# Embedding gather, three compressed interaction layers and a top MLP

A Trainium2 kernel in raw Bass, and a series of changes to it. Each change is traced through the code, then its result is given.

The kernel gathers 39 embeddings per row in eight chunks of 128, transposes them on the tensor engine, stores them to `x0_dram` and reloads them per step as shifted tiles and as replicated pair tiles. GpSimd forms the layer-0 products; the vector engine forms the products of layers 1 and 2 in the eight-slot ring `prod`, and for groups in `SPLIT` the scalar engine rounds a high part into `high` while the vector engine leaves the remainder in `low` (for `TAIL`, whose last tile alone is split, in the upper half of `high`). The tensor engine accumulates each layer in its own PSUM bank `z_ps[l]`, and the scalar engine reads it in `relus` to feed the next layer and the direct sums. Two prologue steps run layers 0 and 1 ahead; each later body runs layers 0, 2 and 1, and the last two bodies run layer 2 alone. Counting semaphores such as `s_prod`, `s_used`, `s_hi`, `s_lo`, `s_d` and `s_sum2` order the engines, and a small MLP on the summed outputs ends the kernel.

## The inputs

The reference program's inputs, by name, type and shape:

~~~text
dense_ctx: float32 [1024, 16]
ids: int32 [1024, 39]
tbl_0: float32 [125000, 16]
tbl_1: float32 [1000, 16]
tbl_2: float32 [1000, 16]
tbl_3: float32 [125000, 16]
tbl_4: float32 [1000, 16]
tbl_5: float32 [125000, 16]
tbl_6: float32 [12500, 16]
tbl_7: float32 [1250, 16]
tbl_8: float32 [1250, 16]
tbl_9: float32 [125000, 16]
tbl_10: float32 [1000, 16]
tbl_11: float32 [1000, 16]
tbl_12: float32 [12500, 16]
tbl_13: float32 [12500, 16]
tbl_14: float32 [12500, 16]
tbl_15: float32 [1000, 16]
tbl_16: float32 [1250, 16]
tbl_17: float32 [125000, 16]
tbl_18: float32 [1000, 16]
tbl_19: float32 [1000, 16]
tbl_20: float32 [125000, 16]
tbl_21: float32 [1000, 16]
tbl_22: float32 [125000, 16]
tbl_23: float32 [1000, 16]
tbl_24: float32 [125000, 16]
tbl_25: float32 [125000, 16]
tbl_26: float32 [12500, 16]
tbl_27: float32 [1000, 16]
tbl_28: float32 [1000, 16]
tbl_29: float32 [125000, 16]
tbl_30: float32 [1000, 16]
tbl_31: float32 [12500, 16]
tbl_32: float32 [1250, 16]
tbl_33: float32 [12500, 16]
tbl_34: float32 [125000, 16]
tbl_35: float32 [12500, 16]
tbl_36: float32 [12500, 16]
tbl_37: float32 [125000, 16]
tbl_38: float32 [125000, 16]
W_top1: float32 [272, 512]
b_top1: float32 [512]
W_top2: float32 [512, 256]
b_top2: float32 [256]
W_top3: float32 [256, 1]
L0_rec_w0: float32 [39, 39, 128]
L0_rec_w1: float32 [39, 64, 128]
L0_rec_w2: float32 [39, 64, 128]
L0_rec_b0: float32 [128]
L0_rec_b1: float32 [128]
L0_rec_b2: float32 [128]
~~~

## The kernel

This version passes the check below.

~~~python
import concourse.bass as bass
from concourse import mybir
FP32 = mybir.dt.float32
FP32R = mybir.dt.float32r
I32 = mybir.dt.int32
ALU = mybir.AluOpType
ACT = mybir.ActivationFunctionType
AX = mybir.AxisListType
B, F, D, S = 1024, 39, 16, 128
HALF = S // 2
CHUNK = 128
CHUNKS = B // CHUNK
QS = 4
SB = CHUNK // QS
N = SB * D
STEPS = CHUNKS * QS
SHIFTS = (F + 1) // 2
SLOTS = S // F
ROWS0 = SLOTS * F
TILES0 = -(-SHIFTS // SLOTS)
LAST0 = (SHIFTS - SLOTS * (TILES0 - 1)) * F
TILES = (F + 1) // 2
LASTT = (F - 2 * (TILES - 1)) * HALF
GT = 2
GROUPS = [(a, a + GT) for a in (*range(0, TILES - 2 * GT, GT), TILES - GT, TILES - 2 * GT)]
NG = len(GROUPS)
TAIL = NG - 2
SPLIT = {1: (0, 2, 3, 5, 6, TAIL), 2: (2, 4, 5, 6, TAIL)}
TWICE = {1: (0, 2, 4, 6), 2: (2, 4, 6)}
POOL_GROUPS = [(0, 4), (4, TILES0)]
G_FIRST = 2 * NG
G_STEP = 2 * NG
K_FIRST = 2 * len(SPLIT[1])
K_STEP = len(SPLIT[1]) + len(SPLIT[2])
GATHERS = 20
PAIRS = (0, 6, 12, TILES)
RELU0_AFTER = 5
RELU2_AFTER = 4
TR_AT = 1
SUM2_AT = 9
SUM01_AT = 6
RING = 8
HRING = 4
J1, J2, DENSE = 512, 256, 16
MN = 512
def rows_of(layer, tile):
    if layer == 0:
        return LAST0 if tile == TILES0 - 1 else ROWS0
    return LASTT if tile == TILES - 1 else S
def is_split(layer, t):
    if layer == 0:
        return False
    g = next(g for g, (a, b) in enumerate(GROUPS) if a <= t < b)
    return g in SPLIT[layer] and (g != TAIL or t == TILES - 1)
def tile_at(layer, t):
    before = [(l, x) for l in range(3) for x in range(TILES if l else TILES0)]
    before = before[:before.index((layer, t))]
    return sum(is_split(*x) == is_split(layer, t) for x in before)
def build(nc, dense, ids, tables, wa, wb, w1, w2, biases, wt1, bt1, wt2, bt2, wt3, ident, out):
    def sb(name, shape, dt=FP32):
        return nc.alloc_sbuf_tensor(name, shape, dt)
    sem = nc.alloc_semaphore
    x0_dram = nc.dram_tensor("x0_scratch", [STEPS, 2 * F, N], FP32).ap()
    ids_all = sb("ids_all", [CHUNK, CHUNKS, F], I32)
    ids_now = sb("ids_now", [CHUNK, F], I32)
    emb = sb("emb", [CHUNK, F * D])
    x0t = sb("x0t", [F, QS, D, SB])
    eye = sb("eye", [128, 128])
    x0_rep = sb("x0_rep", [ROWS0, N])
    x0_shift = sb("x0_shift", [ROWS0, TILES0, N])
    x0_pair = sb("x0_pair", [S, 2, TILES, N])
    direct01 = sb("direct01", [S, 2, N])
    direct2 = sb("direct2", [S, N])
    logit01 = sb("logit01", [S, B])
    logit2 = sb("logit2", [S, B])
    prod_ptr = nc.sbuf_base
    prod = sb("prod", [S, RING, GT, N])
    low = nc.alloc_sbuf_tensor_at("low", [S, RING, GT, N], FP32R, offset=prod_ptr)
    high = sb("high", [S, HRING, GT, N], FP32R)
    kinds = [is_split(l, t) for l in range(3) for t in range(TILES if l else TILES0)]
    n32, nsp = kinds.count(False), kinds.count(True)
    w_32 = sb("w_32", [S, n32, S])
    w_hi = sb("w_hi", [S, nsp, S], FP32R)
    w_lo = sb("w_lo", [S, nsp, S], FP32R)
    bias = sb("bias", [S, 3])
    bias_t1 = sb("bias_t1", [128, J1 // 128])
    bias_t2 = sb("bias_t2", [128, J2 // 128])
    w_t3 = sb("w_t3", [128, J2 // 128])
    stage = prod[:, :, :, :].rearrange("p r g n -> p (r g n)").rearrange("p (t s) -> p t s", s=S)
    STAGE = {0: 0, 1: 2 * TILES0, 2: 2 * TILES0 + TILES}
    even = x0_pair[:, 0, :, :].rearrange("p t n -> p (t n)")
    odd = x0_pair[:, 1, :, :].rearrange("p t n -> p (t n)")
    w_t1 = even[:, 0:3 * J1].rearrange("p (k j) -> p k j", k=3)
    w_t2 = even[:, 3 * J1:3 * J1 + 4 * J2].rearrange("p (k j) -> p k j", k=4)
    dense_t = even[0:DENSE, 3 * J1 + 4 * J2:3 * J1 + 4 * J2 + B]
    y_row = even[0:1, 3 * J1 + 4 * J2 + B:3 * J1 + 4 * J2 + 2 * B]
    dense_in = even[:, 3 * J1 + 4 * J2 + 2 * B:3 * J1 + 4 * J2 + 2 * B + CHUNKS * DENSE].rearrange(
        "p (c f) -> p c f", f=DENSE)
    h1 = odd[:, 0:4 * B].rearrange("p (m b) -> p m b", m=4)
    h2 = odd[:, 4 * B:6 * B].rearrange("p (m b) -> p m b", m=2)
    z_ps = {l: nc.alloc_psum_tensor(f"z{l}_ps", [S, N], FP32) for l in range(3)}
    tr_ps = [nc.alloc_psum_tensor(f"tr{i}_ps", [S, N], FP32) for i in range(2)]
    x_dup = {l: nc.alloc_psum_tensor(f"x{l}_dup", [S, N], FP32) for l in (1, 2)}
    mlp_ps = list(z_ps.values())
    MR = len(mlp_ps)
    s_ids, s_idsc, s_eye, s_dense = sem("ids_loaded"), sem("ids_copied"), sem("eye_loaded"), sem("dense_loaded")
    s_w, s_bias, s_wz = sem("weights_loaded"), sem("biases_loaded"), sem("weights_zeroed")
    s_xz = sem("x0_pads_zeroed")
    s_ws, s_wp = sem("weights_summed"), sem("weights_ready")
    s_emb = sem("emb_gathered")
    s_tr, s_trc, s_scr = sem("transposed"), sem("transposes_copied"), sem("x0_stored")
    s_shift = sem("shifts_loaded")
    s_pair = [[sem(f"pairs_loaded_{p}_{part}") for part in range(len(PAIRS) - 1)] for p in ("even", "odd")]
    s_prod0, s_used0 = sem("layer0_products_ready"), sem("layer0_products_used")
    s_prod, s_used = sem("products_ready"), sem("products_used")
    s_hi, s_lo = sem("high_ready"), sem("low_ready")
    s_z = {l: sem(f"z{l}_ready") for l in range(3)}
    s_x = {1: sem("x1_ready"), 2: sem("x2_ready")}
    s_d = {l: sem(f"direct{l}_ready") for l in range(3)}
    s_sum01, s_sum2 = sem("direct01_summed"), sem("direct2_summed")
    s_wt = sem("mlp_weights_loaded")
    s_dtr, s_dtc = sem("dense_transposed"), sem("dense_copied")
    s_m, s_mr = sem("mlp_product_ready"), sem("mlp_relu_done")
    s_out = sem("y_stored")
    s_pe_note, s_pool_note = sem("transposes_begun"), sem("gathers_begun")
    s_sp_note = sem("chunk_loads_begun")
    def layers_of(c, q):
        if c is None:
            return (0, 1)
        return (2,) if q >= QS - 2 and isinstance(c, int) and c == CHUNKS - 1 else (0, 2, 1)
    def start_of(c, q, layer):
        if c is None:
            return NG * q, len(SPLIT[1]) * q
        g, k = G_FIRST + G_STEP * q + G_STEP * QS * c, K_FIRST + K_STEP * q + K_STEP * QS * c
        if isinstance(c, int) and c == CHUNKS - 1 and q == QS - 1:
            return g - NG, k - len(SPLIT[1])
        return (g, k) if layer in (0, 2) else (g + NG, k + len(SPLIT[2]))
    def step_of(c, q, layer):
        return q if c is None else QS * c + (q + (0 if layer == 2 else 2))
    def slot_of(c, q, layer):
        return start_of(c if c is None or layers_of(c, q) == (2,) else 0, q, layer)
    block = nc.Block()
    with block:
        @block.sync
        def _(sp):
            sp.dma_start(ids_all[:, :, :], ids.rearrange("(c p) f -> p c f", p=CHUNK)).then_inc(s_ids, 16)
            sp.dma_start(eye[:, :], ident).then_inc(s_eye, 16)
            sp.wait_ge(s_wz, 1)
            full = ROWS0 * (TILES0 - 1)
            sp.dma_start(stage[0:ROWS0, 0:TILES0 - 1, :],
                         wa[0:full, :].rearrange("(t p) s -> p t s", p=ROWS0)).then_inc(s_w, 16)
            sp.dma_start(stage[0:LAST0, TILES0 - 1, :], wa[full:full + LAST0, :]).then_inc(s_w, 16)
            sp.dma_start(stage[F:ROWS0, TILES0, :], wb[F:ROWS0, :]).then_inc(s_w, 16)
            sp.dma_start(stage[0:ROWS0, TILES0 + 1:2 * TILES0 - 1, :],
                         wb[ROWS0:full, :].rearrange("(t p) s -> p t s", p=ROWS0)).then_inc(s_w, 16)
            sp.dma_start(stage[0:LAST0, 2 * TILES0 - 1, :], wb[full:full + LAST0, :]).then_inc(s_w, 16)
            for l, w in ((1, w1), (2, w2)):
                flat = w.rearrange("h k s -> (h k) s")
                n = S * (TILES - 1)
                sp.dma_start(stage[:, STAGE[l]:STAGE[l] + TILES - 1, :],
                             flat[0:n, :].rearrange("(t p) s -> p t s", p=S)).then_inc(s_w, 16)
                sp.dma_start(stage[0:LASTT, STAGE[l] + TILES - 1, :], flat[n:n + LASTT, :]).then_inc(s_w, 16)
            def row(i, r):
                return x0_dram[i, r, :]
            def load_shifts(i):
                for j in range(SLOTS):
                    tiles = len(range(j, SHIFTS, SLOTS))
                    at = row(i, j)
                    sp.dma_start(x0_shift[j * F:(j + 1) * F, 0:tiles, :],
                                 bass.AP(at.tensor, at.offset, [[N, F], [SLOTS * N, tiles], [1, N]])).then_inc(s_shift, 16)
                    sp.dma_start(x0_rep[j * F:(j + 1) * F, :], x0_dram[i, 0:F, :]).then_inc(s_shift, 16)
            def load_pairs(i, parity):
                for part, (t0, t1) in enumerate(zip(PAIRS, PAIRS[1:])):
                    if not (isinstance(i, int) and i < 2):
                        sp.wait_ge(s_prod, G_STEP * i + (G_FIRST - 2 * G_STEP + (NG if t1 == TILES else t1 // GT)))
                    for j in range(2):
                        tiles = len(range(2 * t0 + j, min(2 * t1, F), 2))
                        at = row(i, 2 * t0 + j)
                        sp.dma_start(x0_pair[j * HALF:(j + 1) * HALF, parity, t0:t0 + tiles, :],
                                     bass.AP(at.tensor, at.offset, [[0, HALF], [2 * N, tiles], [1, N]])
                                     ).then_inc(s_pair[parity][part], 16)
            def chunk(c):
                sp.wait_ge(s_scr, 32 * (c + 1))
                sp.sem_inc(s_sp_note, 1)
                for q in range(QS):
                    i = QS * c + q
                    if not (isinstance(c, int) and i == 0):
                        sp.wait_ge(s_used0, i)
                    load_shifts(i)
                    load_pairs(i, q % 2)
            sp.wait_ge(s_xz, 1)
            chunk(0)
            with sp.Fori(1, CHUNKS) as c:
                chunk(c)
            sp.wait_ge(s_prod, start_of(CHUNKS - 1, QS - 2, 2)[0] + NG)
            sp.dma_start(dense_in, dense.rearrange("(c p) f -> p c f", p=CHUNK)).then_inc(s_dense, 16)
            sp.dma_start(w_t1[:, 0:2, :], wt1[0:2 * S, :].rearrange("(k p) j -> p k j", p=S)).then_inc(s_wt, 16)
            sp.dma_start(w_t1[0:DENSE, 2, :], wt1[2 * S:2 * S + DENSE, :]).then_inc(s_wt, 16)
            sp.dma_start(w_t2, wt2.rearrange("(k p) j -> p k j", p=128)).then_inc(s_wt, 16)
            sp.wait_ge(s_mr, 2 * 4 + 2 * 2 + 2)
            sp.dma_start(out.rearrange("b o -> o b"), y_row[:, :]).then_inc(s_out, 16)
            sp.wait_ge(s_out, 16)
        @block.gpsimd
        def _(pool):
            pool.wait_ge(s_ids, 16)
            def indices(c):
                nc.gpsimd.tensor_copy(ids_now[:, :], ids_all[:, c, :]).then_inc(s_idsc, 1)
                pool.wait_ge(s_idsc, c + 1)
                pool.sem_inc(s_pool_note, 1)
            def gather(f0, f1):
                for f in range(f0, f1):
                    pool.indirect_dma_start(emb[:, f * D:(f + 1) * D], None, tables[f][:, :],
                                            bass.IndirectOffsetOnAxis(ap=ids_now[:, f:f + 1], axis=0)).then_inc(s_emb, 16)
            def store(c):
                pool.wait_ge(s_trc, QS * (c + 1))
                for half in range(2):
                    dst = x0_dram[bass.ds(QS * c, QS), half * F:(half + 1) * F, :]
                    pool.dma_start(dst.rearrange("q f n -> f q n"),
                                   x0t[:, :, :, :].rearrange("f q d b -> f q (d b)")).then_inc(s_scr, 16)
            def products0(step):
                pool.wait_ge(s_shift, 2 * SLOTS * 16 * (step + 1))
                for a, b in POOL_GROUPS:
                    nc.gpsimd.tensor_tensor(x0_shift[:, a:b, :], x0_shift[:, a:b, :],
                                            x0_rep[:, :].unsqueeze(1).to_broadcast([ROWS0, b - a, N]),
                                            ALU.mult).then_inc(s_prod0, 1)
            indices(0)
            gather(0, F)
            store(0)
            products0(0)
            products0(1)
            with pool.Fori(0, CHUNKS - 1) as c:
                pool.wait_ge(s_tr, QS * (c + 1))
                pool.wait_ge(s_emb, 16 * F * (c + 1))
                indices(c + 1)
                gather(0, GATHERS)
                products0(QS * c + 2)
                gather(GATHERS, F)
                products0(QS * c + 3)
                store(c + 1)
                products0(QS * c + 4)
                products0(QS * c + 5)
            for q in range(2, QS):
                products0(QS * (CHUNKS - 1) + q)
        @block.tensor
        def _(pe):
            def transposes(c):
                pe.wait_ge(s_emb, 16 * F * (c + 1))
                rows = emb[:, :].rearrange("b (f d) -> b d f", d=D)
                for r in range(4):
                    if not (isinstance(c, int) and c == 0 and r < 2):
                        pe.wait_ge(s_trc, 4 * c + r - 1)
                    pe.sem_inc(s_pe_note, 1)
                    for d in range(4):
                        last = nc.tensor.transpose(tr_ps[r % 2][0:F, d * CHUNK:(d + 1) * CHUNK],
                                                   rows[:, 4 * r + d, :], eye[:, :])
                    last.then_inc(s_tr, 1)
            def layer(l, c, q, step):
                g0, k0 = start_of(c, q, l)
                sg, sk = slot_of(c, q, l)
                if l == 2:
                    pe.wait_ge(s_d[l], step + 1)
                elif not (isinstance(step, int) and step == 0):
                    pe.wait_ge(s_d[l], step)
                if l == 0:
                    for g, (a, b) in enumerate(POOL_GROUPS):
                        pe.wait_ge(s_prod0, len(POOL_GROUPS) * step + g + 1)
                        for t in range(a, b):
                            n = rows_of(l, t)
                            last = nc.tensor.matmul(z_ps[l][:, :], w_32[0:n, tile_at(l, t), :], x0_shift[0:n, t, :],
                                                    start=(t == 0), stop=(t == TILES0 - 1))
                    last.then_inc(s_used0, 1)
                    return
                k = 0
                left = sum((3 if rows_of(l, t) > HALF else 2) if is_split(l, t) else 1
                           for t in range(TILES))
                first = [True]
                def product(w, p):
                    nonlocal left
                    left -= 1
                    last = nc.tensor.matmul(z_ps[l][:, :], w, p, start=first[0], stop=(left == 0))
                    first[0] = False
                    return last
                for g, (a, b) in enumerate(GROUPS):
                    slot = (sg + g) % RING
                    if g in SPLIT[l]:
                        hslot = (sk + k) % HRING
                        if g == TAIL:
                            pe.wait_ge(s_prod, g0 + g + 1)
                            for t in range(a, b - 1):
                                product(w_32[0:rows_of(l, t), tile_at(l, t), :], prod[0:rows_of(l, t), slot, t - a, :])
                            at = tile_at(l, b - 1)
                            pe.wait_ge(s_hi, k0 + k + 1)
                            product(w_lo[0:LASTT, at, :], high[0:LASTT, hslot, 0, :])
                            pe.wait_ge(s_lo, k0 + k + 1)
                            last = product(w_hi[:, at, :], high[:, hslot, 0, :])
                        else:
                            pe.wait_ge(s_hi, k0 + k + 1)
                            for t in range(a, b):
                                n, at = rows_of(l, t), tile_at(l, t)
                                product(w_hi[0:n, at, :], high[0:n, hslot, t - a, :])
                                product(w_lo[0:n, at, :], high[0:n, hslot, t - a, :])
                            pe.wait_ge(s_lo, k0 + k + 1)
                            for t in range(a, b):
                                n, at = rows_of(l, t), tile_at(l, t)
                                last = product(w_hi[0:n, at, :], low[0:n, slot, t - a, :])
                        k += 1
                    else:
                        pe.wait_ge(s_prod, g0 + g + 1)
                        for t in range(a, b):
                            n, at = rows_of(l, t), tile_at(l, t)
                            last = product(w_32[0:n, at, :], prod[0:n, slot, t - a, :])
                    last.then_inc(s_used, 1)
            pe.wait_ge(s_eye, 16)
            transposes(0)
            pe.wait_ge(s_wp, 1)
            for step in range(2):
                layer(0, None, step, step)
                layer(1, None, step, step)
            def body(c, q):
                for l in layers_of(c, q):
                    layer(l, c, q, step_of(c, q, l))
                    if l == 0 and q == TR_AT and not (isinstance(c, int) and c == CHUNKS - 1):
                        transposes(c + 1)
            with pe.Fori(0, CHUNKS - 1) as c:
                for q in range(QS):
                    body(c, q)
            for q in range(QS):
                body(CHUNKS - 1, q)
            pe.wait_ge(s_dense, 16)
            for r in range(2):
                for j in range(4):
                    last = nc.tensor.transpose(tr_ps[r][0:DENSE, j * CHUNK:(j + 1) * CHUNK],
                                               dense_in[:, 4 * r + j, :], eye[:, :])
                last.then_inc(s_dtr, 1)
            pe.wait_ge(s_wt, 48)
            pe.wait_ge(s_d[2], STEPS + 1)
            pe.wait_ge(s_dtc, 2)
            pe.wait_ge(s_sum01, STEPS + 2)
            pe.wait_ge(s_sum2, STEPS + 1)
            n = 0
            for nb in range(B // MN):
                cols = slice(nb * MN, (nb + 1) * MN)
                for m in range(J1 // 128):
                    if n >= MR:
                        pe.wait_ge(s_mr, n - MR + 1)
                    ps = mlp_ps[n % MR]
                    js = slice(m * 128, (m + 1) * 128)
                    nc.tensor.matmul(ps[:, :], w_t1[:, 0, js], logit01[:, cols], start=True, stop=False)
                    nc.tensor.matmul(ps[:, :], w_t1[:, 1, js], logit2[:, cols], start=False, stop=False)
                    nc.tensor.matmul(ps[:, :], w_t1[0:DENSE, 2, js], dense_t[:, cols],
                                     start=False, stop=True).then_inc(s_m, 1)
                    n += 1
            for nb in range(B // MN):
                cols = slice(nb * MN, (nb + 1) * MN)
                pe.wait_ge(s_mr, 4 * (nb + 1))
                for m in range(J2 // 128):
                    pe.wait_ge(s_mr, n - MR + 1)
                    js = slice(m * 128, (m + 1) * 128)
                    for k in range(4):
                        last = nc.tensor.matmul(mlp_ps[n % MR][:, :], w_t2[:, k, js], h1[:, k, cols],
                                                start=(k == 0), stop=(k == 3))
                    last.then_inc(s_m, 1)
                    n += 1
            for nb in range(B // MN):
                cols = slice(nb * MN, (nb + 1) * MN)
                pe.wait_ge(s_mr, 8 + 2 * (nb + 1))
                pe.wait_ge(s_mr, n - MR + 1)
                for k in range(2):
                    last = nc.tensor.matmul(mlp_ps[n % MR][0:1, :], w_t3[:, k:k + 1], h2[:, k, cols],
                                            start=(k == 0), stop=(k == 1))
                last.then_inc(s_m, 1)
                n += 1
        @block.scalar
        def _(act):
            with nc.allow_non_contiguous_dma("one column of biases"):
                for l in range(3):
                    act.dma_start(bias[:, l:l + 1], biases[l].unsqueeze(1)).then_inc(s_bias, 16)
                act.dma_start(bias_t1[:, :], bt1.rearrange("(m p) -> p m", p=128)).then_inc(s_bias, 16)
                act.dma_start(bias_t2[:, :], bt2.rearrange("(m p) -> p m", p=128)).then_inc(s_bias, 16)
                act.dma_start(w_t3[:, :], wt3.rearrange("(m p) o -> p (m o)", p=128)).then_inc(s_bias, 16)
            def copy_transposes(c):
                if not (isinstance(c, int) and c == 0):
                    act.wait_ge(s_scr, 32 * c)
                for r in range(4):
                    act.wait_ge(s_tr, 4 * c + r + 1)
                    nc.scalar.copy(x0t[:, :, 4 * r:4 * r + 4, :],
                                   tr_ps[r % 2][0:F, :].rearrange("f (d q b) -> f q d b", d=4, q=QS)).then_inc(s_trc, 1)
            def round_high(l, g, c, q):
                g0, k0 = start_of(c, q, l)
                sg, sk = slot_of(c, q, l)
                k = SPLIT[l].index(g)
                a, b = GROUPS[g]
                n = S
                act.wait_ge(s_prod, g0 + g + 1)
                if not (c is None and sk + k < HRING):
                    act.wait_ge(s_used, g0 + g - groups_back(c, q, l, g, HRING) + 1)
                if g == TAIL:
                    nc.scalar.copy(high[0:LASTT, (sk + k) % HRING, 0, :],
                                   prod[0:LASTT, (sg + g) % RING, b - 1 - a, :]).then_inc(s_hi, 1)
                else:
                    nc.scalar.copy(high[0:n, (sk + k) % HRING, 0:b - a, :],
                                   prod[0:n, (sg + g) % RING, 0:b - a, :]).then_inc(s_hi, 1)
            def groups_back(c, q, l, g, back):
                before = (1,) * q if c is None else (1, 2) if q == QS - 1 and layers_of(c, q) == (2,) else (1,)
                order = [(y, x) for y in before + layers_of(c, q) if y for x in range(NG)]
                here = at = max(n for n, x in enumerate(order) if x == (l, g))
                while back:
                    at -= 1
                    back -= order[at][1] in SPLIT[order[at][0]]
                assert at >= 0
                return here - at
            def relus(l, step, parity, groups=None):
                if l == 0:
                    act.wait_ge(s_used0, step + 1)
                else:
                    act.wait_ge(s_used, groups)
                first = isinstance(step, int) and step == 0
                if l < 2:
                    if not first:
                        act.wait_ge(s_prod, NG if l == 0 and isinstance(step, int) and step == 1
                                    else G_STEP * step + (G_FIRST + (-2 * G_STEP if l == 0 else NG - G_STEP)))
                    nc.scalar.activation(x_dup[l + 1][0:HALF, :], z_ps[l][0:HALF, :], ACT.Relu, bias=bias[0:HALF, l:l + 1])
                    nc.scalar.activation(x_dup[l + 1][HALF:S, :], z_ps[l][0:HALF, :], ACT.Relu,
                                         bias=bias[0:HALF, l:l + 1]).then_inc(s_x[l + 1], 1)
                    act.wait_ge(s_sum01, step + 1)
                    nc.scalar.activation(direct01[l * HALF:(l + 1) * HALF, parity, :], z_ps[l][HALF:S, :], ACT.Relu,
                                         bias=bias[HALF:S, l:l + 1]).then_inc(s_d[l], 1)
                else:
                    act.wait_ge(s_sum2, step + 1)
                    nc.scalar.activation(direct2[:, :], z_ps[l][:, :], ACT.Relu, bias=bias[:, l:l + 1]).then_inc(s_d[l], 1)
            act.wait_ge(s_bias, 96)
            copy_transposes(0)
            relus(0, 0, 0)
            for g in SPLIT[1]:
                round_high(1, g, None, 0)
            relus(1, 0, 0, NG)
            relus(0, 1, 1)
            for g in SPLIT[1]:
                round_high(1, g, None, 1)
            def body(c, q):
                start = start_of(c, q, 2)[0]
                layers = layers_of(c, q)
                for g in range(NG):
                    if g == RELU0_AFTER and 0 in layers:
                        relus(0, QS * c + (q + 2), q % 2)
                        if q == TR_AT and not (isinstance(c, int) and c == CHUNKS - 1):
                            copy_transposes(c + 1)
                    if g in SPLIT[2]:
                        round_high(2, g, c, q)
                if 1 in layers or q == QS - 2:
                    relus(1, QS * c + (q + 1), (q + 1) % 2, start)
                for g in range(NG if 1 in layers else 0):
                    if g == RELU2_AFTER:
                        relus(2, QS * c + q, q % 2, start + NG)
                    if g in SPLIT[1]:
                        round_high(1, g, c, q)
                if 1 not in layers:
                    relus(2, QS * c + q, q % 2, start + NG)
            with act.Fori(0, CHUNKS - 1) as c:
                for q in range(QS):
                    body(c, q)
            for q in range(QS):
                body(CHUNKS - 1, q)
            act.wait_ge(s_prod, start_of(CHUNKS - 1, QS - 2, 2)[0] + NG)
            for r in range(2):
                act.wait_ge(s_dtr, r + 1)
                nc.scalar.copy(dense_t[:, r * MN:(r + 1) * MN], tr_ps[r][0:DENSE, :]).then_inc(s_dtc, 1)
            n = 0
            for dst, b_col, m_tiles in ((h1, bias_t1, 4), (h2, bias_t2, 2)):
                for nb in range(B // MN):
                    for m in range(m_tiles):
                        act.wait_ge(s_m, n + 1)
                        nc.scalar.activation(dst[:, m, nb * MN:(nb + 1) * MN], mlp_ps[n % MR][:, :], ACT.Relu,
                                             bias=b_col[:, m:m + 1]).then_inc(s_mr, 1)
                        n += 1
            for nb in range(B // MN):
                act.wait_ge(s_m, n + 1)
                nc.scalar.copy(y_row[:, nb * MN:(nb + 1) * MN], mlp_ps[n % MR][0:1, :]).then_inc(s_mr, 1)
                n += 1
        @block.vector
        def _(dve):
            for t in (TILES0 - 1, TILES0):
                nc.vector.memset(stage[:, t, :], 0.0)
            nc.vector.memset(stage[:, 2 * TILES0 - 1, :], 0.0).then_inc(s_sum2, 1)
            nc.vector.memset(stage[:, STAGE[1] + TILES - 1, :], 0.0).then_inc(s_d[2], 1)
            nc.vector.memset(stage[:, STAGE[2] + TILES - 1, :], 0.0).then_inc(s_wz, 1)
            nc.vector.memset(x0_shift[:, TILES0 - 1, :], 0.0).then_inc(s_sum01, 2)
            nc.vector.memset(x0_pair[HALF:S, :, TILES - 1, :], 0.0).then_inc(s_xz, 1)
            dve.wait_ge(s_w, 9 * 16)
            nc.vector.tensor_tensor(stage[0:ROWS0, 0:TILES0, :], stage[0:ROWS0, 0:TILES0, :],
                                    stage[0:ROWS0, TILES0:2 * TILES0, :], ALU.add).then_inc(s_ws, 1)
            dve.wait_ge(s_ws, 1)
            def weights_of(split):
                for l in range(3):
                    n = ROWS0 if l == 0 else S
                    for t in range(TILES if l else TILES0):
                        if is_split(l, t) == split:
                            yield stage[0:n, STAGE[l] + t, :], (slice(0, n), tile_at(l, t))
            for raw, at in weights_of(False):
                nc.vector.tensor_copy(w_32[at], raw)
            for raw, at in weights_of(True):
                last = nc.vector.tensor_copy(w_hi[at], raw)
            last.then_inc(s_ws, 1)
            dve.wait_ge(s_ws, 2)
            for raw, at in weights_of(True):
                last = nc.vector.tensor_tensor(w_lo[at], raw, w_hi[at].bitcast(FP32), ALU.subtract)
            last.then_inc(s_ws, 1)
            dve.wait_ge(s_ws, 3)
            for l in (1, 2):
                at = tile_at(l, TILES - 1)
                last = nc.vector.tensor_copy(w_hi[HALF:S, at, :], w_hi[0:HALF, at, :])
            last.then_inc(s_wp, 1)
            dve.wait_ge(s_wp, 1)
            ring = prod[:, :, :, :].rearrange("p r g n -> p (r g) n")
            def products(l, g, groups, c, q, step, parity):
                g0, _ = start_of(c, q, l)
                sg, _ = slot_of(c, q, l)
                a, b = GROUPS[g][0], GROUPS[g + groups - 1][1]
                if not (c is None and g0 + g + groups <= RING):
                    dve.wait_ge(s_used, g0 + g + groups - RING)
                slot = (sg + g) % RING
                if g == 0:
                    dve.wait_ge(s_x[l], step + 1)
                for part, first_tile in enumerate(PAIRS[:-1]):
                    if l == 1 and a <= first_tile < b:
                        dve.wait_ge(s_pair[parity][part], 16 * (step + 2 - parity))
                nc.vector.tensor_tensor(ring[:, slot * GT:slot * GT + b - a, :], x0_pair[:, parity, a:b, :],
                                        x_dup[l][:, :].unsqueeze(1).to_broadcast([S, b - a, N]),
                                        ALU.mult).then_inc(s_prod, groups)
            def low_parts(l, g, c, q):
                _, k0 = start_of(c, q, l)
                sg, sk = slot_of(c, q, l)
                k = SPLIT[l].index(g)
                a, b = GROUPS[g]
                n = S
                slot = (sg + g) % RING
                dve.wait_ge(s_hi, k0 + k + 1)
                if g == TAIL:
                    hs = (sk + k) % HRING
                    nc.vector.tensor_tensor(high[HALF:S, hs, 0, :], prod[0:LASTT, slot, b - 1 - a, :],
                                            high[0:LASTT, hs, 0, :].bitcast(FP32), ALU.subtract).then_inc(s_lo, 1)
                    return
                nc.vector.tensor_tensor(low[0:n, slot, 0:b - a, :], prod[0:n, slot, 0:b - a, :],
                                        high[0:n, (sk + k) % HRING, 0:b - a, :].bitcast(FP32), ALU.subtract).then_inc(s_lo, 1)
            def sum_direct(l, src, dst, step, count):
                dve.wait_ge(s_d[l], step + (2 if l == 2 else 1))
                nc.vector.tensor_reduce(dst[:, bass.ds(SB * step, SB)], src.rearrange("p (d b) -> p b d", d=D),
                                        AX.X, ALU.add).then_inc(count, 1)
            def flow(layers, c, q):
                due = []
                for l in layers:
                    if l == 0:
                        continue
                    step, parity = step_of(c, q, l), q % 2
                    g = 0
                    while g < NG:
                        groups = 2 if g in TWICE[l] else 1
                        products(l, g, groups, c, q, step, parity)
                        for at in due:
                            low_parts(*at, c, q)
                        due = [(l, x) for x in range(g, g + groups) if x in SPLIT[l]]
                        g += groups
                        if l == 2 and g == SUM01_AT:
                            sum_direct(1, direct01[:, parity, :], logit01, step, s_sum01)
                        if l == 1 and g == SUM2_AT and c is not None:
                            sum_direct(2, direct2[:, :], logit2, step - 2, s_sum2)
                        if layers == (2,) and q == QS - 1 and g == SUM2_AT:
                            sum_direct(2, direct2[:, :], logit2, step - 1, s_sum2)
                if layers == (2,) and q == QS - 1:
                    sum_direct(2, direct2[:, :], logit2, step, s_sum2)
            flow((0, 1), None, 0)
            flow((0, 1), None, 1)
            def body(c, q):
                flow(layers_of(c, q), c, q)
            with dve.Fori(0, CHUNKS - 1) as c:
                for q in range(QS):
                    body(c, q)
            for q in range(QS):
                body(CHUNKS - 1, q)
def kernel(dense_ctx, ids, W_top1, b_top1, W_top2, b_top2, W_top3,
           L0_rec_w0, L0_rec_w1, L0_rec_w2, L0_rec_b0, L0_rec_b1, L0_rec_b2, **tables):
    import numpy as np
    import concourse.bacc as bacc
    from concourse.bass_utils import run_bass_kernel_spmd
    nc = bacc.Bacc("TRN2", target_bir_lowering=False, num_devices=1)
    arrays = {}
    def given(name, a):
        arrays[name] = np.ascontiguousarray(a)
        return nc.dram_tensor(name, arrays[name].shape, mybir.dt.from_np(arrays[name].dtype), kind="ExternalInput").ap()
    h = np.tile(np.arange(F), SHIFTS)
    k = (h + np.repeat(np.arange(SHIFTS), F)) % F
    w0 = np.asarray(L0_rec_w0)
    args = [given("dense_ctx", dense_ctx), given("ids", ids), [given(f"tbl_{f}", tables[f"tbl_{f}"]) for f in range(F)],
            given("w0_hk", w0[h, k]), given("w0_kh", w0[k, h]), given("w1", L0_rec_w1), given("w2", L0_rec_w2),
            [given("b0", L0_rec_b0), given("b1", L0_rec_b1), given("b2", L0_rec_b2)],
            given("w_top1", W_top1), given("b_top1", b_top1), given("w_top2", W_top2), given("b_top2", b_top2),
            given("w_top3", W_top3), given("identity", np.eye(128, dtype=np.float32))]
    out = nc.dram_tensor("y", (B, 1), FP32, kind="ExternalOutput").ap()
    build(nc, *args, out)
    r = run_bass_kernel_spmd(nc, [arrays], core_ids=[0])
    return r.results[0]["y"]
~~~

## The check

Each version is built for the chip and then run in the instruction-level simulator with its race detector on. The run must end, and the outputs must be finite and agree with the reference within bounds. A version can fail by a data race (a PSUM bank conflict among them), a semaphore race, a deadlock, NaN or inf, wrong values, a read of memory that it has not written, or a refusal by the build. The simulator fills memory that was never written with NaN and refuses most reads of bytes that still belong to an earlier tile.

## Change 1, to the kernel above

~~~diff
--- before.py
+++ after.py
@@ -257,9 +257,7 @@
             def layer(l, c, q, step):
                 g0, k0 = start_of(c, q, l)
                 sg, sk = slot_of(c, q, l)
-                if l == 2:
-                    pe.wait_ge(s_d[l], step + 1)
-                elif not (isinstance(step, int) and step == 0):
+                if not (isinstance(step, int) and step == 0):
                     pe.wait_ge(s_d[l], step)
                 if l == 0:
                     for g, (a, b) in enumerate(POOL_GROUPS):
~~~

This change gives layer 2 in the tensor engine's `layer` the same wait as the other layers, on `s_d[l]` at `step` instead of `step + 1`. Two things are to be checked: whether each layer-2 start into `z_ps[2]` follows the previous step's `relus` read, given every increment of `s_d[2]`, and whether that order holds in the last two steps, where `layers_of` returns only `(2,)`.

`s_d[2]` gets one increment from a `stage` memset and one from each `relus(2, ...)`, so it stands at `step + 2` once that step has been read out of `z_ps[2]`. The new wait at `step` is met by the read of two steps earlier. In bodies with layers `(0, 2, 1)` another path supplies the order: ACT runs `relus(2, ...)` at `RELU2_AFTER = 4`, ahead of `round_high` for layer-1 groups 5, 6 and 8, and the tensor engine waits on `s_hi` for those groups before the next layer 2.

Steps 30 and 31 have no layer 1 between them. Step 31 waits for 31, which the memset and reads 0 to 29 already give. Groups 0 and 1 are outside `SPLIT[2]`, so their four matmuls wait only on `s_prod`. Their products need `s_x[2]` at 32 from `relus(1, 31, ...)`, which ACT runs before `relus(2, 30, ...)`.

Those matmuls can therefore write `z2_ps` while ACT reads step 30 there. The Trainium skill's page "PSUM — Partial Sum Buffer" calls this a bank collision.

Verdict: it fails with a data race.

Result: the version failed with a data race.

~~~text
PsumBankConflict: PSUM bank conflict (core 0): Activation READ(z2_ps) and the earlier PE WRITE(z2_ps) both use PSUM bank 2, partitions 0-31, and nothing orders them: the earlier instruction is PE instruction #2815 and engine Activation is only synchronized with PE instructions through #2811. Two engines may not access one 2048-byte PSUM bank within the same 32-partition quadrant at the same time, reads included and whether or not their bytes overlap (here partitions 0-127 on PE and 0-127 on Activation): the bank is one single-ported RAM per partition and the hardware does not arbitrate. On trn2 the NEFF runs to completion and NRT reports TRAINIUM_NC_ERROR_TYPE_PSUM_COLLISION (NRT_EXEC_COMPLETED_WITH_ERR, code 1004), a colliding read can return corrupted data and a colliding Activation or DVE write is mostly dropped; measured for every pairing of a PE write, an Activation read or write and a DVE read or write in one block, clean across quadrants and across banks. Order the two with a semaphore wait, or put them on different banks. (neuron-cc's scheduler fences such pairs, in a pass concourse does not run; Tile serializes the accesses to each PSUM bank.)
[cut]
~~~

## Change 2, to the kernel above

~~~diff
--- before.py
+++ after.py
@@ -25,7 +25,7 @@
 GROUPS = [(a, a + GT) for a in (*range(0, TILES - 2 * GT, GT), TILES - GT, TILES - 2 * GT)]
 NG = len(GROUPS)
 TAIL = NG - 2
-SPLIT = {1: (0, 2, 3, 5, 6, TAIL), 2: (2, 4, 5, 6, TAIL)}
+SPLIT = {1: (0, 1, 2, 3, 6, TAIL), 2: (4, 5, 6, TAIL)}
 TWICE = {1: (0, 2, 4, 6), 2: (2, 4, 6)}
 POOL_GROUPS = [(0, 4), (4, TILES0)]
 G_FIRST = 2 * NG
@@ -123,7 +123,6 @@
     s_m, s_mr = sem("mlp_product_ready"), sem("mlp_relu_done")
     s_out = sem("y_stored")
     s_pe_note, s_pool_note = sem("transposes_begun"), sem("gathers_begun")
-    s_sp_note = sem("chunk_loads_begun")
     def layers_of(c, q):
         if c is None:
             return (0, 1)
@@ -181,7 +180,6 @@
                                      ).then_inc(s_pair[parity][part], 16)
             def chunk(c):
                 sp.wait_ge(s_scr, 32 * (c + 1))
-                sp.sem_inc(s_sp_note, 1)
                 for q in range(QS):
                     i = QS * c + q
                     if not (isinstance(c, int) and i == 0):
@@ -257,9 +255,7 @@
             def layer(l, c, q, step):
                 g0, k0 = start_of(c, q, l)
                 sg, sk = slot_of(c, q, l)
-                if l == 2:
-                    pe.wait_ge(s_d[l], step + 1)
-                elif not (isinstance(step, int) and step == 0):
+                if not (isinstance(step, int) and step == 0):
                     pe.wait_ge(s_d[l], step)
                 if l == 0:
                     for g, (a, b) in enumerate(POOL_GROUPS):
@@ -333,10 +329,10 @@
                                                dense_in[:, 4 * r + j, :], eye[:, :])
                 last.then_inc(s_dtr, 1)
             pe.wait_ge(s_wt, 48)
-            pe.wait_ge(s_d[2], STEPS + 1)
+            pe.wait_ge(s_d[2], STEPS)
             pe.wait_ge(s_dtc, 2)
             pe.wait_ge(s_sum01, STEPS + 2)
-            pe.wait_ge(s_sum2, STEPS + 1)
+            pe.wait_ge(s_sum2, STEPS)
             n = 0
             for nb in range(B // MN):
                 cols = slice(nb * MN, (nb + 1) * MN)
@@ -426,7 +422,8 @@
                     nc.scalar.activation(direct01[l * HALF:(l + 1) * HALF, parity, :], z_ps[l][HALF:S, :], ACT.Relu,
                                          bias=bias[HALF:S, l:l + 1]).then_inc(s_d[l], 1)
                 else:
-                    act.wait_ge(s_sum2, step + 1)
+                    if not first:
+                        act.wait_ge(s_sum2, step)
                     nc.scalar.activation(direct2[:, :], z_ps[l][:, :], ACT.Relu, bias=bias[:, l:l + 1]).then_inc(s_d[l], 1)
             act.wait_ge(s_bias, 96)
             copy_transposes(0)
@@ -479,10 +476,8 @@
                 n += 1
         @block.vector
         def _(dve):
-            for t in (TILES0 - 1, TILES0):
+            for t in (TILES0 - 1, TILES0, 2 * TILES0 - 1, STAGE[1] + TILES - 1):
                 nc.vector.memset(stage[:, t, :], 0.0)
-            nc.vector.memset(stage[:, 2 * TILES0 - 1, :], 0.0).then_inc(s_sum2, 1)
-            nc.vector.memset(stage[:, STAGE[1] + TILES - 1, :], 0.0).then_inc(s_d[2], 1)
             nc.vector.memset(stage[:, STAGE[2] + TILES - 1, :], 0.0).then_inc(s_wz, 1)
             nc.vector.memset(x0_shift[:, TILES0 - 1, :], 0.0).then_inc(s_sum01, 2)
             nc.vector.memset(x0_pair[HALF:S, :, TILES - 1, :], 0.0).then_inc(s_xz, 1)
@@ -542,8 +537,8 @@
                     return
                 nc.vector.tensor_tensor(low[0:n, slot, 0:b - a, :], prod[0:n, slot, 0:b - a, :],
                                         high[0:n, (sk + k) % HRING, 0:b - a, :].bitcast(FP32), ALU.subtract).then_inc(s_lo, 1)
-            def sum_direct(l, src, dst, step, count):
-                dve.wait_ge(s_d[l], step + (2 if l == 2 else 1))
+            def sum_direct(src, dst, step, ready, count):
+                dve.wait_ge(ready, step + 1)
                 nc.vector.tensor_reduce(dst[:, bass.ds(SB * step, SB)], src.rearrange("p (d b) -> p b d", d=D),
                                         AX.X, ALU.add).then_inc(count, 1)
             def flow(layers, c, q):
@@ -561,13 +556,11 @@
                         due = [(l, x) for x in range(g, g + groups) if x in SPLIT[l]]
                         g += groups
                         if l == 2 and g == SUM01_AT:
-                            sum_direct(1, direct01[:, parity, :], logit01, step, s_sum01)
+                            sum_direct(direct01[:, parity, :], logit01, step, s_d[1], s_sum01)
                         if l == 1 and g == SUM2_AT and c is not None:
-                            sum_direct(2, direct2[:, :], logit2, step - 2, s_sum2)
-                        if layers == (2,) and q == QS - 1 and g == SUM2_AT:
-                            sum_direct(2, direct2[:, :], logit2, step - 1, s_sum2)
-                if layers == (2,) and q == QS - 1:
-                    sum_direct(2, direct2[:, :], logit2, step, s_sum2)
+                            sum_direct(direct2[:, :], logit2, step - 2, s_d[2], s_sum2)
+                if layers == (2,):
+                    sum_direct(direct2[:, :], logit2, step, s_d[2], s_sum2)
             flow((0, 1), None, 0)
             flow((0, 1), None, 1)
             def body(c, q):
~~~

This change alters the split groups of layers 1 and 2, drops the memsets' increments of `s_sum2` and `s_d[2]`, lowers the matching waits, simplifies the final sums and removes `s_sp_note`. Two things are to be checked: whether every wait on `s_d[2]` and `s_sum2` names the count its producer reaches there, and whether `hslot` reuse in `high` agrees with the new `SPLIT` in `round_high`, `low_parts` and `layer`.

`relus(2, ...)` now gives `s_d[2]` all its increments, so step i leaves it at i + 1. `layer` waits for `step`, which is the previous read of `z_ps[2]`; `sum_direct` waits for `step + 1`. The sum of step i leaves `s_sum2` at i + 1, and `relus` waits for `step`, the previous sum. Bodies 0 to 29 sum at `SUM2_AT`, bodies 30 and 31 after their last product and low part, so `relus(2, ...)` can finish there. Both final waits ask for `STEPS` = 32 and get 32.

`K_FIRST` is 12 and `K_STEP` is 6 + 4 = 10. Layer 2 of body i starts at 12 + 10i and layer 1 at 16 + 10i; the last body starts at 322 - 6 = 316 = 312 + 4. Forty splits per chunk is a multiple of `HRING`, so `slot_of` with c = 0 names the same slot for all three engines. `groups_back` steps four splits back: (2, 4) waits for (1, 2), (1, 0) for (2, 4), (1, 6) for (1, 0). Each slot is released before `round_high` fills it.

The removed `s_sp_note` lines were an allocation and an increment.

Verdict: it passes the check.

Result: the version passed the check.

## Change 3, on top of change 2

~~~diff
--- before.py
+++ after.py
@@ -31,13 +31,13 @@
 G_FIRST = 2 * NG
 G_STEP = 2 * NG
 K_FIRST = 2 * len(SPLIT[1])
-K_STEP = len(SPLIT[1]) + len(SPLIT[2])
+K_STEP = K_FIRST + len(SPLIT[2])
 GATHERS = 20
 PAIRS = (0, 6, 12, TILES)
 RELU0_AFTER = 5
-RELU2_AFTER = 4
+RELU2_AFTER = 6
 TR_AT = 1
-SUM2_AT = 9
+SUM2_AT = 8
 SUM01_AT = 6
 RING = 8
 HRING = 4
~~~

This change computes `K_STEP` as `K_FIRST + len(SPLIT[2])`, raises `RELU2_AFTER` to 6 and lowers `SUM2_AT` to 8. Two things are to be checked: whether `flow` reaches `g == SUM2_AT` and its `sum_direct` can wait for the moved `relus(2, ...)` without a cycle, and whether the `k0` that `start_of` returns equals the increments made to `s_hi` and `s_lo` before that layer.

Layer 1 in `flow` moves g through 0, 2, 4, 6, 8, 9, so 8 is reached after products 6 and 7. The low parts of groups 0 to 3 are issued by then. ACT reaches `relus(2, ...)` at g = 6 after `round_high` of groups 0 to 3, and it waits for `s_used` at `start + NG`, which is layer 2 alone. That wait forms no cycle.

`K_STEP` is now 12 + 4 = 16, while one body adds 6 + 4 = 10 to `s_hi`. Body 0 starts at 12 and agrees. In body 1 `start_of` gives 28 for layer 2, yet `s_hi` stands at 12 + 10 = 22.

There the vector engine issues products 0 to 7, bringing `s_prod` to 48, and then `low_parts` of group 4 waits for `s_hi` at 29. ACT rounds groups 4, 5 and 6, reaching 25, and in `round_high` of `TAIL` waits for `s_prod` at 40 + 8 + 1 = 49. Product 8 would give that, but it stands behind the waiting `low_parts`. ACT and the vector engine wait for each other.

Verdict: it deadlocks.

Result: the version deadlocked.

~~~text
DeadlockException: Deadlock detected!
simulate(): machine quiescent with 20 timeline(s) still parked — deadlock:
  Core 0: ACT waits for DVE, DVE waits for ACT.
  The program has branches, so an instruction said to be still to come may never run.
  Core 0: ACT is stuck at I-2206 (EventSemaphore, just before kernel.py:394): products_ready (Sem123) is 48 a
~~~

## Change 4, on top of change 2

~~~diff
--- before.py
+++ after.py
@@ -25,7 +25,7 @@
 GROUPS = [(a, a + GT) for a in (*range(0, TILES - 2 * GT, GT), TILES - GT, TILES - 2 * GT)]
 NG = len(GROUPS)
 TAIL = NG - 2
-SPLIT = {1: (0, 1, 2, 3, 6, TAIL), 2: (4, 5, 6, TAIL)}
+SPLIT = {1: (0, 2, 3, 5, 6, TAIL), 2: (2, 4, 5, 6, TAIL)}
 TWICE = {1: (0, 2, 4, 6), 2: (2, 4, 6)}
 POOL_GROUPS = [(0, 4), (4, TILES0)]
 G_FIRST = 2 * NG
@@ -35,9 +35,9 @@
 GATHERS = 20
 PAIRS = (0, 6, 12, TILES)
 RELU0_AFTER = 5
-RELU2_AFTER = 4
+RELU2_AFTER = 6
 TR_AT = 1
-SUM2_AT = 9
+SUM2_AT = 8
 SUM01_AT = 6
 RING = 8
 HRING = 4
~~~

This change returns `SPLIT` to six groups in layer 1 and five in layer 2, raises `RELU2_AFTER` to 6 and lowers `SUM2_AT` to 8. Two things are to be checked: whether `sum_direct` at `SUM2_AT` waits only on a `relus(2, ...)` that needs no later vector work, and whether `K_STEP` and `slot_of` keep the `high` slots and `s_hi` counts consistent across engines.

Layer 1 in `flow` issues products 0-1, 2-3, 4-5 and 6-7, and with them the low parts of groups 0, 2, 3 and 5, before g reaches `SUM2_AT = 8`. ACT comes to `relus(2, ...)` at g = 6, after `round_high` of groups 0, 2, 3 and 5. Those need `s_prod` only up to the sixth layer-1 product, and their `high` slots were held by (2, 4), (2, 5), (2, 6) and (2, 8). `relus` itself waits for `s_used` at `start + NG`, all of layer 2, whose products and low parts are already issued, and for `s_sum2` at `step`, the previous sum. The vector engine can wait there without blocking anything ACT needs.

`K_STEP` is 6 + 5 = 11 and `K_FIRST` is 12. Layer 2 of body i starts at 12 + 11i, layer 1 five later, and body 31 at 353 - 6 = 347 = 342 + 5. Each value equals the `s_hi` and `s_lo` increments before it. A chunk holds 44 splits, a multiple of `HRING = 4`, so the c = 0 slots of `slot_of` hold in every trip, the same in `round_high`, `low_parts` and `layer`.

Verdict: it passes the check.

Result: the version passed the check.

## Change 5, on top of change 4

~~~diff
--- before.py
+++ after.py
@@ -25,13 +25,13 @@
 GROUPS = [(a, a + GT) for a in (*range(0, TILES - 2 * GT, GT), TILES - GT, TILES - 2 * GT)]
 NG = len(GROUPS)
 TAIL = NG - 2
-SPLIT = {1: (0, 2, 3, 5, 6, TAIL), 2: (2, 4, 5, 6, TAIL)}
+SPLIT = {1: (0, 1, 2, 3, 6, TAIL), 2: (4, 5, 6, TAIL)}
 TWICE = {1: (0, 2, 4, 6), 2: (2, 4, 6)}
 POOL_GROUPS = [(0, 4), (4, TILES0)]
 G_FIRST = 2 * NG
 G_STEP = 2 * NG
 K_FIRST = 2 * len(SPLIT[1])
-K_STEP = len(SPLIT[1]) + len(SPLIT[2])
+K_STEP = K_FIRST + len(SPLIT[2])
 GATHERS = 20
 PAIRS = (0, 6, 12, TILES)
 RELU0_AFTER = 5
@@ -517,7 +517,7 @@
                 if g == 0:
                     dve.wait_ge(s_x[l], step + 1)
                 for part, first_tile in enumerate(PAIRS[:-1]):
-                    if l == 1 and a <= first_tile < b:
+                    if l == 1 and a == first_tile:
                         dve.wait_ge(s_pair[parity][part], 16 * (step + 2 - parity))
                 nc.vector.tensor_tensor(ring[:, slot * GT:slot * GT + b - a, :], x0_pair[:, parity, a:b, :],
                                         x_dup[l][:, :].unsqueeze(1).to_broadcast([S, b - a, N]),
~~~

This change alters the split groups of layers 1 and 2, computes `K_STEP` as `K_FIRST + len(SPLIT[2])`, and makes `products` wait on `s_pair` only when `a == first_tile`. Two things are to be checked: whether each `products` call waits for every part of `x0_pair` it reads, for all `a:b` that `TWICE` produces, and whether `start_of` advances `k0` by the `s_hi` and `s_lo` increments of one step.

`PAIRS` cuts `x0_pair` into tiles 0-5, 6-11 and 12-19, each part loaded under its own semaphore in `s_pair`. With `TWICE[1]` as `(0, 2, 4, 6)`, layer 1 calls `products` on 0:4, 4:8, 8:12, 12:16, 18:20 and 16:18. The test `a == first_tile` is true for a = 0 and a = 12; no call starts at tile 6.

So the call on 4:8 reads tiles 6 and 7 having waited for part 0 only. In prologue step 0 it reads the even half of `x0_pair` while the sync engine's load of part 1 can still be landing, because `pairs_loaded_even_1` has not been waited for. Part 0's count says nothing of part 1, whose loads are issued later and under their own semaphore. This is a race on `x0_pair`.

The second place is faulty too. `K_STEP` becomes 12 + 4 = 16 against ten increments per body, so layer 2 of body 1 starts at 28 while `s_hi` stands at 22. That wait lies in body 1; the unordered read comes in the prologue and is met first.

Verdict: it fails with a data race.

Result: the version failed with a data race.

~~~text
RaceCondition: Single-core race (core 0)
READ(x0_pair) without proper synchronization with prior op WRITE(x0_pair) that updates pairs_loaded_even_1 to 16, but this READ only waited on pairs_loaded_even_1 >= 0. The prior op is SDMA packets on HWDGE queue of SP (qSPDynamicHW) engines 0,1,2,3,4,5,6,7,8,9,10,11,12,13,14,15 (#17 on engine 0).
Prior Instruction I-75 :  SP DMACopy out=[dt.float32@x0_pair_set+3072:[[20480, 64], [512, 6], [1, 512]]] in=[dt.float32@x0_scratch_set+6144:[[0, 64], [1024, 6], [1, 512]]] queue=qSPDynamicHW mode=Copy oob_is_err=True cce_op=AluOpType.bypass single_packet=False ant_dge_precooked=False  update:S[pairs_loaded_even_1]+=16
[cut]
~~~

## Change 6, to the kernel above

~~~diff
--- before.py
+++ after.py
@@ -426,7 +426,8 @@
                     nc.scalar.activation(direct01[l * HALF:(l + 1) * HALF, parity, :], z_ps[l][HALF:S, :], ACT.Relu,
                                          bias=bias[HALF:S, l:l + 1]).then_inc(s_d[l], 1)
                 else:
-                    act.wait_ge(s_sum2, step + 1)
+                    if not first:
+                        act.wait_ge(s_sum2, step)
                     nc.scalar.activation(direct2[:, :], z_ps[l][:, :], ACT.Relu, bias=bias[:, l:l + 1]).then_inc(s_d[l], 1)
             act.wait_ge(s_bias, 96)
             copy_transposes(0)
~~~

This change makes `relus` for layer 2 wait for `s_sum2` at `step` instead of `step + 1`, with no wait at a literal step 0. Two things are to be checked: whether every overwrite of `direct2` follows the previous step's `sum_direct` read, given all increments of `s_sum2` and the `s_used` wait, and whether that order also holds in the last two steps, where `layers_of` returns `(2,)`.

`s_sum2` starts at 1 from the memset, and the sum of step j leaves it at j + 2, so a wait at `step` proves only the sum of `step - 2`. The step passed in the first loop trip is an expression, so its wait is at 0 and is met. The other wait in `relus` is `s_used` at `start + NG`, every layer-2 group of the step. The sum of step i - 1 stands in body i - 1 at `SUM2_AT = 9`, ahead of all layer-2 products of body i on the vector engine, which is strict FIFO by the Trainium skill's page "PSUM — Partial Sum Buffer". Those products feed the matmuls that raise `s_used`, so the read of `direct2` precedes its overwrite.

For step 30, `s_used` must reach 630; the products of groups 620 to 629 follow the sum of step 29 in body 29. For step 31 it must reach 640. The sum of step 30 stands after the product of g = 8 and before that of g = 9, and 640 needs g = 9. The order holds in both steps, and the final wait for `s_sum2` at 33 is met.

Verdict: it passes the check.

Result: the version passed the check.

## Change 7, on top of change 4

~~~diff
--- before.py
+++ after.py
@@ -25,7 +25,7 @@
 GROUPS = [(a, a + GT) for a in (*range(0, TILES - 2 * GT, GT), TILES - GT, TILES - 2 * GT)]
 NG = len(GROUPS)
 TAIL = NG - 2
-SPLIT = {1: (0, 2, 3, 5, 6, TAIL), 2: (2, 4, 5, 6, TAIL)}
+SPLIT = {1: (0, 1, 2, 3, 6, TAIL), 2: (4, 5, 6, TAIL)}
 TWICE = {1: (0, 2, 4, 6), 2: (2, 4, 6)}
 POOL_GROUPS = [(0, 4), (4, TILES0)]
 G_FIRST = 2 * NG
@@ -255,7 +255,9 @@
             def layer(l, c, q, step):
                 g0, k0 = start_of(c, q, l)
                 sg, sk = slot_of(c, q, l)
-                if not (isinstance(step, int) and step == 0):
+                if l == 2:
+                    pe.wait_ge(s_d[l], step + 1)
+                elif not (isinstance(step, int) and step == 0):
                     pe.wait_ge(s_d[l], step)
                 if l == 0:
                     for g, (a, b) in enumerate(POOL_GROUPS):
~~~

This change alters the split groups of layers 1 and 2 and makes layer 2 in the tensor engine's `layer` wait for `s_d[2]` at `step + 1`. Two things are to be checked: whether `round_high`, `low_parts` and `layer` agree on `high` slots and `s_hi` counts under the new `SPLIT`, and whether `s_d[2]` can reach `step + 1` before that step's layer-2 matmuls run.

`K_STEP` is computed from `SPLIT` as 6 + 4 = 10, and forty splits per chunk is a multiple of `HRING = 4`. `round_high`, `low_parts` and `layer` take slots and counts from `slot_of` and `start_of`, so body 0 begins layer 2 at 12 on all three engines, which is what two prologue steps of six add. The first place holds.

In the version it starts from, `s_d[2]` is raised only by `relus(2, ...)`, so it is 0 at body 0. The new wait asks for `step + 1` = 1 before the first layer-2 matmul of step 0. The one increment that gives 1 follows a `relus` wait for `s_used` at 20 + 10 = 30, and groups 20 to 29 are those very matmuls.

The circle closes with the counts. The tensor engine stops with `s_used` at 20. The vector engine issues products 0 to 7, bringing `s_prod` to 28, then waits for `s_used` at 21 to reuse a ring slot for g = 8. ACT waits in `round_high` of `TAIL` for `s_prod` at 29, ahead of `relus(2, ...)`. None of the three can move.

Verdict: it deadlocks.

Result: the version deadlocked.

~~~text
DeadlockException: Deadlock detected!
simulate(): machine quiescent with 8 timeline(s) still parked — deadlock:
  Core 0: DVE waits for PE, PE waits for ACT, ACT waits for DVE.
  The program has branches, so an instruction said to be still to come may never run.
  Core 0: DVE is stuck at I-2755 (TensorTensor, kernel.py:524): products_used (Sem124) is 20 and must be >= 21. PE I-881 (Matmult, kernel.py:278) would add 1, but comes 2 instructions after I-3390, where PE is stuck; 139 more instructions would add to it.
  Core 0: PE is stuck at I-3390 (FusedRegOps, just before kernel.py:278): direct2_ready (Sem134) is 0 and must be >= 1. ACT I-2142 (Activation, kernel.py:429) would add 1, but comes 21 instructions after I-2101, where ACT is stuck; 7 more instructions would add to it.
[cut]
~~~
